# First full version of batched cross-attention with split float32r matmuls, written as five hand-synchronised engine streams that loop over the batch

A Trainium2 kernel in raw Bass, reviewed for correctness before it was run.

## The reference

~~~python
import numpy as np
import jax
import jax.numpy as jnp
def _softmax(x, axis=-1):
    return jax.nn.softmax(x, axis=axis)
def _gelu(x):
    return jax.nn.gelu(x, approximate=True)
def _silu(x):
    return jax.nn.silu(x)
def _sigmoid(x):
    return jax.nn.sigmoid(x)
def _layernorm(x, axis=-1, eps=1e-05):
    m = jnp.mean(x, axis=axis, keepdims=True)
    v = jnp.var(x, axis=axis, keepdims=True)
    return (x - m) / jnp.sqrt(v + eps)
def _scatter_add(tgt, idx, src, axis=0):
    return tgt.at[idx].add(src)
def _segment_sum(src, seg, n):
    return jax.ops.segment_sum(src, seg, n)
kernel_name = 'mk_xattn_seq_d1_seqx_r2_d3dc25'
def setup_inputs(seed: int=0):
    np.random.seed(seed)
    _w = jnp.asarray
    def _rec_inputs():
        import jax
        import jax.numpy as jnp
        _rk = jax.random.key(seed)
        x = -0.0003929 + 0.9999 * jax.random.normal(jax.random.fold_in(_rk, 1), (8, 512, 1024), jnp.float32)
        _lenS = 512 - jax.random.randint(jax.random.fold_in(_rk, 7), (8,), 0, max(1, 512 // 4) + 1, jnp.int32)
        _lenS2 = 512 - jax.random.randint(jax.random.fold_in(_rk, 8), (8,), 0, max(1, 512 // 4) + 1, jnp.int32)
        _ctx_2048P = jax.random.normal(jax.random.fold_in(_rk, 11), (8, 16, 1024), jnp.float32)
        _ctx_2048c = jax.random.dirichlet(jax.random.fold_in(_rk, 511), 0.3 * jnp.ones((16,), jnp.float32), (8, 512))
        _ctx_2048t = jnp.einsum('bsk,bkd->bsd', _ctx_2048c, _ctx_2048P)
        _ctx_2048t = _ctx_2048t * jax.lax.rsqrt(jnp.mean(jnp.square(_ctx_2048t)) + 1e-12) * 0.953939
        ctx_2048 = 2.81802e-05 + 1.00001 * (_ctx_2048t + 0.3 * jax.random.normal(jax.random.fold_in(_rk, 611), (8, 512, 1024), jnp.float32))
        return (x, ctx_2048)
    x, ctx_2048 = _rec_inputs()
    def _L0_xattn_setup():
        import jax, jax.numpy as jnp
        import numpy as np
        B, C1, C2, N = (8, 512, 512, 1024)
        D = C2 // 8
        key = jax.random.key(seed)
        ks = jax.random.split(key, 8)
        s1 = 1.0 / np.sqrt(C1)
        s2 = 1.0 / np.sqrt(C2)
        return {'x1': jax.random.normal(ks[0], (B, C1, N), jnp.float32), 'x2': jax.random.normal(ks[1], (B, C2, N), jnp.float32), 'Wq': jax.random.uniform(ks[2], (D, C1), jnp.float32, -s1, s1), 'bq': jax.random.uniform(ks[3], (D,), jnp.float32, -s1, s1), 'Wk': jax.random.uniform(ks[4], (D, C2), jnp.float32, -s2, s2), 'bk': jax.random.uniform(ks[5], (D,), jnp.float32, -s2, s2), 'Wv': jax.random.uniform(ks[6], (C1, C2), jnp.float32, -s2, s2), 'bv': jax.random.uniform(ks[7], (C1,), jnp.float32, -s2, s2)}
    _L0_xattn_all = _L0_xattn_setup()
    _L0_xattn_in = {k: v for k, v in _L0_xattn_all.items() if k in ('Wq', 'bq', 'Wk', 'bk', 'Wv', 'bv')}
    del _L0_xattn_all
    return {'x': x, 'ctx_2048': ctx_2048, 'L0_xattn_Wq': _L0_xattn_in['Wq'], 'L0_xattn_bq': _L0_xattn_in['bq'], 'L0_xattn_Wk': _L0_xattn_in['Wk'], 'L0_xattn_bk': _L0_xattn_in['bk'], 'L0_xattn_Wv': _L0_xattn_in['Wv'], 'L0_xattn_bv': _L0_xattn_in['bv']}
def reference(x, ctx_2048, L0_xattn_Wq, L0_xattn_bq, L0_xattn_Wk, L0_xattn_bk, L0_xattn_Wv, L0_xattn_bv):
    import jax
    import jax.numpy as jnp
    def _L0_xattn_ref(x1, x2, Wq, bq, Wk, bk, Wv, bv):
        import jax, jax.numpy as jnp
        import numpy as np
        B, C1, C2, N = (8, 512, 512, 1024)
        D = C2 // 8
        q = jnp.einsum('bcn,dc->bnd', x1, Wq) + bq
        k = jnp.einsum('bcn,dc->bdn', x2, Wk) + bk[:, None]
        v = jnp.einsum('bcn,dc->bdn', x2, Wv) + bv[:, None]
        attn = jax.nn.softmax(jnp.einsum('bnd,bdm->bnm', q, k), axis=2)
        attn_out = jnp.einsum('bcm,bnm->bcn', v, attn)
        return attn_out + x1
    x = _L0_xattn_ref(x, ctx_2048, L0_xattn_Wq, L0_xattn_bq, L0_xattn_Wk, L0_xattn_bk, L0_xattn_Wv, L0_xattn_bv)
    return x
_drawn_inputs = setup_inputs
def setup_inputs(seed=0):
    import zlib
    import numpy as np
    out = dict(_drawn_inputs(seed))
    spreads = {}
    factors = {'L0_xattn_bq': 2.746, 'L0_xattn_bk': 8.0}
    for name, (base, spread) in spreads.items():
        noise = np.random.default_rng([zlib.crc32(name.encode()), seed]).standard_normal(out[name].shape)
        drawn = base * np.exp(spread * noise) if base else spread * noise
        out[name] = jnp.asarray(drawn.astype(out[name].dtype))
    for name, factor in factors.items():
        out[name] = (out[name] * factor).astype(out[name].dtype)
    return out
~~~

## The kernel

A first version; none has passed the check yet.

The kernel computes the whole cross-attention block (q, k and v projections, softmax, weighted sum, residual) for eight batches. Near-fp32 accuracy comes from splitting each matmul operand into a float32r high part and a float32r remainder. Each engine runs its own loop over batches, and monotonic semaphores count free banks and ready tiles. The next batch's loads, projections and first four score tiles are interleaved with the current batch's output matmuls so that TensorE stays busy.

~~~python
from contextlib import ExitStack
import concourse.bass as bass
from concourse import mybir
F32 = mybir.dt.float32
F32R = mybir.dt.float32r
ACT = mybir.ActivationFunctionType
ALU = mybir.AluOpType
AX_X = mybir.AxisListType.X
B, C, N, D = 8, 512, 1024, 64
P = 128
KT = C // P
CT = C // P
MT = N // P
HALVES = 2
NH = N // HALVES
NT = NH // P
ST = HALVES * NT
OG = HALVES * CT
ACC = MT + OG
OUTS = 4
FREE = 2
def build(nc, x1_d, x2_d, wq_d, bq_d, wk_d, bk_d, wv_d, bv_d, out_d):
    with ExitStack() as ctx:
        def sb(name, shape, dt):
            return ctx.enter_context(nc.sbuf_tensor(name, shape, dt))
        def psum(name, shape):
            return ctx.enter_context(nc.psum_tensor(name, shape, F32))
        def sem(name):
            return ctx.enter_context(nc.semaphore(name))
        x1 = sb("x1", [P, 2 * KT * N], F32)
        x2 = sb("x2", [P, 2, N], F32)
        xs_hi = sb("xs_hi", [P, KT, N], F32R)
        xs_lo = sb("xs_lo", [P, KT, N], F32R)
        vt_hi = sb("vt_hi", [P, MT, C], F32R)
        vt_lo = sb("vt_lo", [P, MT, C], F32R)
        probs = sb("probs", [P, NT, N], F32)
        pt_hi = sb("pt_hi", [P, MT, NH], F32R)
        pt_lo = sb("pt_lo", [P, MT, NH], F32R)
        q_st = sb("q_st", [P, N], F32R)
        k_hh = sb("k_hh", [P, N], F32R)
        k_ll = sb("k_ll", [P, N], F32R)
        cross = sb("cross", [D, N], F32)
        full = sb("full", [D, N], F32)
        o_sb = sb("o_sb", [P, OUTS, NH], F32)
        wv_hi = sb("wv_hi", [P, KT, C], F32R)
        wv_lo = sb("wv_lo", [P, KT, C], F32R)
        wq_s = sb("wq_s", [P, KT, P], F32R)
        wk_s = sb("wk_s", [P, KT, P], F32R)
        ident = sb("ident", [P, P], F32)
        bias_q = sb("bias_q", [D, 1], F32)
        bias_k = sb("bias_k", [D, 1], F32)
        bias_v = sb("bias_v", [P, CT], F32)
        negmax = sb("negmax", [P, ST], F32)
        rowsum = sb("rowsum", [P, ST], F32)
        inv = sb("inv", [P, ST], F32)
        wv_raw = probs[:, 0:2, :].rearrange("p a (k c) -> p (a k) c", c=C)
        wq_raw = probs[:, 2, 0:KT * D].rearrange("p (k d) -> p k d", d=D)
        wk_raw = probs[:, 2, KT * D:2 * KT * D].rearrange("p (k d) -> p k d", d=D)
        x0_hi = vt_hi[:].rearrange("p (k a) c -> p k (a c)", k=KT)
        x0_lo = vt_lo[:].rearrange("p (k a) c -> p k (a c)", k=KT)
        acc_ps = psum("acc_ps", [P, 2, NH])
        s_ps = psum("s_ps", [P, 2, 2, NH])
        t_ps = psum("t_ps", [P, 2, NH])
        s_w = sem("s_w")
        s_wv = sem("s_wv")
        s_x1 = [sem(f"s_x1_{k}") for k in range(KT)]
        s_x2 = [sem(f"s_x2_{i}") for i in range(2)]
        s_out = [sem(f"s_out_{i}") for i in range(OUTS)]
        s_id0 = sem("s_id0")
        s_id = sem("s_id")
        s_whi = sem("s_whi")
        s_wlo = sem("s_wlo")
        s_x0hi = sem("s_x0hi")
        s_x0lo = sem("s_x0lo")
        s_xhi = sem("s_xhi")
        s_xlo = sem("s_xlo")
        s_q = sem("s_q")
        s_k = sem("s_k")
        s_cross = sem("s_cross")
        s_qsum = sem("s_qsum")
        s_ksum = sem("s_ksum")
        s_qhi = sem("s_qhi")
        s_qlo = sem("s_qlo")
        s_khi = sem("s_khi")
        s_klo = sem("s_klo")
        s_s = sem("s_s")
        s_max = sem("s_max")
        s_exp = sem("s_exp")
        s_inv = sem("s_inv")
        s_norm = sem("s_norm")
        s_t = sem("s_t")
        s_thi = sem("s_thi")
        s_tlo = sem("s_tlo")
        s_v = sem("s_v")
        s_vhi = sem("s_vhi")
        s_o = sem("s_o")
        s_acc = sem("s_acc")
        block = ctx.enter_context(nc.Block())
        def x1_tile(b, k, lo=0, n=N):
            at = (b % 2) * (KT * N) + (k * N + lo)
            return x1[:, bass.ds(at, n)]
        @block.sync
        def _(sp):
            def load_x2(b, k):
                sp.dma_start(x2[:, k % 2, :], x2_d[b, k * P:(k + 1) * P, :]).then_inc(s_x2[k % 2], 16)
            def store(b, h, c):
                g = h * CT + c
                sp.wait_ge(s_acc, b * ACC + FREE + MT + g + 1)
                sp.dma_start(out_d[b, c * P:(c + 1) * P, h * NH:(h + 1) * NH],
                             o_sb[:, g % OUTS, :]).then_inc(s_out[g % OUTS], 16)
            def batch(b, last):
                if not last:
                    nb = b + 1
                    sp.wait_ge(s_acc, b * ACC + FREE)
                    for k in range(KT):
                        sp.dma_start(x1_tile(nb, k),
                                     x1_d[nb, k * P:(k + 1) * P, :]).then_inc(s_x1[k], 16)
                    for k in range(2):
                        sp.wait_ge(s_xlo, b * 2 * KT + 3 + k)
                        load_x2(nb, k)
                for h in range(HALVES):
                    for c in range(CT):
                        store(b, h, c)
                        if not last and h == 0 and c in (1, 2):
                            sp.wait_ge(s_xlo, b * 2 * KT + 2 * KT + c)
                            load_x2(nb, 1 + c)
            for k in range(2):
                sp.dma_start(x1_tile(0, k), x1_d[0, k * P:(k + 1) * P, :]).then_inc(s_x1[k], 16)
            sp.dma_start(wq_raw, wq_d.rearrange("(k p) d -> p k d", p=P)).then_inc(s_w, 16)
            sp.dma_start(wk_raw, wk_d.rearrange("(k p) d -> p k d", p=P)).then_inc(s_w, 16)
            sp.dma_start(bias_q[:], bq_d.rearrange("(d a) -> d a", a=1)).then_inc(s_w, 16)
            sp.dma_start(bias_k[:], bk_d.rearrange("(d a) -> d a", a=1)).then_inc(s_w, 16)
            sp.dma_start(bias_v[:], bv_d.rearrange("(p c) -> p c", p=P)).then_inc(s_w, 16)
            for k in range(2, KT):
                sp.dma_start(x1_tile(0, k), x1_d[0, k * P:(k + 1) * P, :]).then_inc(s_x1[k], 16)
            load_x2(0, 0)
            load_x2(0, 1)
            sp.dma_start(wv_raw, wv_d.rearrange("(k p) c -> p k c", p=P)).then_inc(s_wv, 16)
            for k in range(2, KT):
                sp.wait_ge(s_xlo, k - 1)
                load_x2(0, k)
            with sp.Fori(0, B - 1) as b:
                batch(b, False)
            batch(B - 1, True)
            for i in range(OUTS):
                sp.wait_ge(s_out[i], 16 * (B * OG // OUTS + 1))
        @block.gpsimd
        def _(pool):
            nc.gpsimd.memset(ident[:], 0.0).then_inc(s_id0, 1)
            pool.wait_ge(s_id0, 1)
            nc.gpsimd.affine_select(out=ident[:], in_=ident[:], compare_op=ALU.not_equal, fill=1.0, base=0,
                                    pattern=[[-1, P]], channel_multiplier=1).then_inc(s_id, 1)
            def low(k, src):
                nc.gpsimd.tensor_tensor(xs_lo[:, k, :], src, xs_hi[:, k, :].bitcast(F32),
                                        ALU.subtract).then_inc(s_xlo, 1)
            for k in range(KT):
                pool.wait_ge(s_xhi, k + 1)
                low(k, x2[:, k % 2, :])
            with pool.Fori(0, B - 1) as b:
                done = b * 2 * KT + KT
                for k in range(KT):
                    pool.wait_ge(s_xhi, done + k + 1)
                    low(k, x1_tile(b + 1, k))
                for k in range(KT):
                    pool.wait_ge(s_xhi, done + KT + k + 1)
                    low(k, x2[:, k % 2, :])
        @block.scalar
        def _(act):
            def copy(out, in_):
                return nc.scalar.activation(out, in_, ACT.Copy)
            def round_x2(b, k):
                act.wait_ge(s_x2[k % 2], (b * 2 + k // 2 + 1) * 16)
                copy(xs_hi[:, k, :], x2[:, k % 2, :]).then_inc(s_xhi, 1)
            def cross_rows(slot):
                copy(cross[:], s_ps[D:2 * D, slot, :, :].rearrange("p a n -> p (a n)")).then_inc(s_cross, 1)
            def q_post(b, slot):
                act.wait_ge(s_q, b + 1)
                cross_rows(slot)
                act.wait_ge(s_qsum, b + 1)
                copy(q_st[0:D, :], full[:]).then_inc(s_qhi, 1)
            def k_post(b, slot):
                act.wait_ge(s_k, b + 1)
                act.wait_ge(s_qsum, b + 1)
                cross_rows(slot)
                act.wait_ge(s_ksum, b + 1)
                for half in range(2):
                    copy(k_hh[half * D:(half + 1) * D, :], full[:]).then_inc(s_khi, 1)
            def exp(b, t, slot):
                act.wait_ge(s_max, b * ST + t + 1)
                nc.scalar.activation(probs[:, t % NT, :], s_ps[:, slot, :, :].rearrange("p a n -> p (a n)"),
                                     ACT.Exp, bias=negmax[:, t:t + 1],
                                     accum_out=rowsum[:, t:t + 1]).then_inc(s_exp, 1)
            def v_hi(b, m):
                act.wait_ge(s_v, b * MT + m + 1)
                copy(vt_hi[:, m, :], acc_ps[:, m % 2, :]).then_inc(s_vhi, 1)
            def t_hi(b, h, m):
                act.wait_ge(s_t, b * 2 * MT + h * MT + m + 1)
                copy(pt_hi[:, m, :], t_ps[:, m % 2, :]).then_inc(s_thi, 1)
            def batch(b, last):
                nb = b + 1
                for m in range(MT):
                    v_hi(b, m)
                    if m >= 2:
                        t_hi(b, 0, m - 2)
                t_hi(b, 0, MT - 2)
                t_hi(b, 0, MT - 1)
                for i in range(NT):
                    exp(b, NT + i, i % 2)
                    if not last:
                        act.wait_ge(s_x1[i], (b + 2) * 16)
                        copy(xs_hi[:, i, :], x1_tile(nb, i)).then_inc(s_xhi, 1)
                if not last:
                    q_post(nb, 0)
                    round_x2(nb, 0)
                    round_x2(nb, 1)
                for m in range(MT):
                    t_hi(b, 1, m)
                    if not last and m in (3, 6):
                        round_x2(nb, 2 + (m == 6))
                if not last:
                    k_post(nb, 1)
                    for i in range(NT):
                        exp(nb, i, i % 2)
            act.wait_ge(s_w, 5 * 16)
            copy(wq_s[:, :, 0:D], wq_raw).then_inc(s_whi, 1)
            copy(wk_s[:, :, 0:D], wk_raw).then_inc(s_whi, 1)
            for k in range(KT):
                act.wait_ge(s_x1[k], 16)
                copy(x0_hi[:, k, :], x1_tile(0, k)).then_inc(s_x0hi, 1)
            for k in range(KT):
                round_x2(0, k)
                if k == 1:
                    act.wait_ge(s_wv, 16)
                    copy(wv_hi[:], wv_raw).then_inc(s_whi, 1)
            q_post(0, 0)
            k_post(0, 1)
            act.wait_ge(s_wlo, 3)
            for i in range(NT):
                exp(0, i, i % 2)
            with act.Fori(0, B - 1) as b:
                batch(b, False)
            batch(B - 1, True)
        @block.vector
        def _(dve):
            def sub(out, a, hi):
                return nc.vector.tensor_tensor(out, a, hi.bitcast(F32), ALU.subtract)
            def join(b, nth, bias, slot, done):
                dve.wait_ge(s_cross, b * 2 + nth + 1)
                nc.vector.scalar_tensor_tensor(
                    out=full[:], in0=s_ps[0:D, slot, :, :].rearrange("p a n -> p (a n)"), scalar=bias[:, 0:1],
                    in1=cross[:], op0=ALU.add, op1=ALU.add).then_inc(done, 1)
            def q_post(b, slot):
                join(b, 0, bias_q, slot, s_qsum)
                dve.wait_ge(s_qhi, b + 1)
                sub(q_st[D:2 * D, :], full[:], q_st[0:D, :]).then_inc(s_qlo, 1)
            def k_post(b, slot):
                dve.wait_ge(s_qlo, b + 1)
                join(b, 1, bias_k, slot, s_ksum)
                for half in range(2):
                    dve.wait_ge(s_khi, b * 2 + half + 1)
                    sub(k_ll[half * D:(half + 1) * D, :], full[:], k_hh[0:D, :]).then_inc(s_klo, 1)
            def neg_max(b, t, slot):
                dve.wait_ge(s_s, b * ST + t + 1)
                nc.vector.tensor_reduce(negmax[:, t:t + 1], s_ps[:, slot, :, :].rearrange("p a n -> p (a n)"),
                                        AX_X, ALU.max, negate=True).then_inc(s_max, 1)
            def normalise(b, t):
                dve.wait_ge(s_exp, b * ST + t + 1)
                nc.vector.reciprocal(inv[:, t:t + 1], rowsum[:, t:t + 1]).then_inc(s_inv, 1)
                dve.wait_ge(s_inv, b * ST + t + 1)
                nc.vector.tensor_scalar(probs[:, t % NT, :], probs[:, t % NT, :], inv[:, t:t + 1], None,
                                        ALU.mult).then_inc(s_norm, 1)
            def v_lo(b, m):
                dve.wait_ge(s_vhi, b * MT + m + 1)
                sub(vt_lo[:, m, :], acc_ps[:, m % 2, :], vt_hi[:, m, :]).then_inc(s_acc, 1)
            def t_lo(b, h, m):
                dve.wait_ge(s_thi, b * 2 * MT + h * MT + m + 1)
                sub(pt_lo[:, m, :], t_ps[:, m % 2, :], pt_hi[:, m, :]).then_inc(s_tlo, 1)
            def out(b, h, c):
                g = h * CT + c
                dve.wait_ge(s_o, b * OG + g + 1)
                dve.wait_ge(s_out[g % OUTS], (b * HALVES + h + 1) * 16)
                nc.vector.scalar_tensor_tensor(
                    out=o_sb[:, g % OUTS, :], in0=acc_ps[:, g % 2, :], scalar=bias_v[:, c:c + 1],
                    in1=x1_tile(b, c, h * NH, NH), op0=ALU.add, op1=ALU.add).then_inc(s_acc, 1)
            def batch(b, last):
                nb = b + 1
                for m in range(MT):
                    v_lo(b, m)
                    if m >= 2:
                        t_lo(b, 0, m - 2)
                t_lo(b, 0, MT - 2)
                t_lo(b, 0, MT - 1)
                neg_max(b, 4, 0)
                neg_max(b, 5, 1)
                normalise(b, 4)
                out(b, 0, 0)
                neg_max(b, 6, 0)
                normalise(b, 5)
                neg_max(b, 7, 1)
                normalise(b, 6)
                out(b, 0, 1)
                normalise(b, 7)
                if not last:
                    q_post(nb, 0)
                out(b, 0, 2)
                for m in range(MT - 1):
                    t_lo(b, 1, m)
                out(b, 0, 3)
                t_lo(b, 1, MT - 1)
                out(b, 1, 0)
                if not last:
                    k_post(nb, 1)
                out(b, 1, 1)
                if not last:
                    neg_max(nb, 0, 0)
                out(b, 1, 2)
                if not last:
                    neg_max(nb, 1, 1)
                    normalise(nb, 0)
                    neg_max(nb, 2, 0)
                    normalise(nb, 1)
                out(b, 1, 3)
                if not last:
                    neg_max(nb, 3, 1)
                    normalise(nb, 2)
                    normalise(nb, 3)
            for i in range(OUTS):
                nc.vector.memset(o_sb[:, i, 0:1], 0.0).then_inc(s_out[i], 16)
            nc.vector.memset(negmax[:], 0.0).then_inc(s_acc, FREE)
            nc.vector.memset(rowsum[:], 0.0).then_inc(s_tlo, FREE)
            dve.wait_ge(s_whi, 1)
            sub(wq_s[:, :, D:2 * D], wq_raw, wq_s[:, :, 0:D]).then_inc(s_wlo, 1)
            dve.wait_ge(s_whi, 2)
            sub(wk_s[:, :, D:2 * D], wk_raw, wk_s[:, :, 0:D]).then_inc(s_wlo, 1)
            for k in range(KT):
                dve.wait_ge(s_x0hi, k + 1)
                sub(x0_lo[:, k, :], x1_tile(0, k), x0_hi[:, k, :]).then_inc(s_x0lo, 1)
            dve.wait_ge(s_whi, 3)
            sub(wv_lo[:], wv_raw, wv_hi[:]).then_inc(s_wlo, 1)
            q_post(0, 0)
            k_post(0, 1)
            neg_max(0, 0, 0)
            neg_max(0, 1, 1)
            normalise(0, 0)
            neg_max(0, 2, 0)
            normalise(0, 1)
            neg_max(0, 3, 1)
            normalise(0, 2)
            normalise(0, 3)
            with dve.Fori(0, B - 1) as b:
                batch(b, False)
            batch(B - 1, True)
        @block.tensor
        def _(pe):
            def project(weights, hi, lo, slot, tiles=None):
                for k in range(KT):
                    if tiles is not None:
                        pe.wait_ge(tiles[0], tiles[1] + k)
                    for part, x in enumerate((hi, lo)):
                        for h in range(HALVES):
                            mm = nc.tensor.matmul(s_ps[:, slot, h, :], weights[:, k, :],
                                                  x[:, k, h * NH:(h + 1) * NH],
                                                  start=(k == 0 and part == 0), stop=(k == KT - 1 and part == 1))
                return mm
            def scores(b, t, slot):
                for h in range(HALVES):
                    cols = slice(h * NH, (h + 1) * NH)
                    nc.tensor.matmul(s_ps[:, slot, h, :], q_st[:, t * P:(t + 1) * P], k_hh[:, cols],
                                     start=True, stop=False)
                    mm = nc.tensor.matmul(s_ps[:, slot, h, :], q_st[:, t * P:(t + 1) * P], k_ll[:, cols],
                                          start=False, stop=True)
                mm.then_inc(s_s, 1)
            def scores_next(b, t):
                if t == 0:
                    pe.wait_ge(s_qsum, b + 1)
                    pe.wait_ge(s_qlo, b + 1)
                    pe.wait_ge(s_klo, b * 2 + 2)
                elif t == 1:
                    pe.wait_ge(s_ksum, b + 1)
                else:
                    pe.wait_ge(s_exp, b * ST + t - 1)
                scores(b, t, t % 2)
            def scores_here(b, t):
                pe.wait_ge(s_exp, b * ST + t - 1)
                scores(b, t, t % 2)
            def turn(b, h, m):
                if m == 0:
                    pe.wait_ge(s_norm, b * ST + (h + 1) * NT)
                pe.wait_ge(s_tlo, b * 2 * MT + h * MT + m + 1)
                for i in range(NT):
                    mm = nc.tensor.transpose(t_ps[:, m % 2, i * P:(i + 1) * P],
                                             probs[:, i, m * P:(m + 1) * P], ident[:])
                mm.then_inc(s_t, 1)
            def v_group(b, m):
                pe.wait_ge(s_acc, b * ACC + m + 1)
                cols = slice(m * P, (m + 1) * P)
                for k in range(KT):
                    for x, w in ((xs_hi, wv_hi), (xs_hi, wv_lo), (xs_lo, wv_hi)):
                        mm = nc.tensor.matmul(acc_ps[:, m % 2, :], x[:, k, cols], w[:, k, :],
                                              start=(k == 0 and w is wv_hi and x is xs_hi),
                                              stop=(k == KT - 1 and x is xs_lo))
                mm.then_inc(s_v, 1)
            def out_part(b, h, c, m):
                g = h * CT + c
                if m == 0:
                    pe.wait_ge(s_acc, b * ACC + MT + g + 1)
                if c == 0:
                    if h == 0 and m == MT - 1:
                        pe.wait_ge(s_acc, b * ACC + FREE + MT)
                    pe.wait_ge(s_tlo, b * 2 * MT + FREE + h * MT + m + 1)
                cols = slice(c * P, (c + 1) * P)
                for v, p in ((vt_hi, pt_hi), (vt_hi, pt_lo), (vt_lo, pt_hi)):
                    mm = nc.tensor.matmul(acc_ps[:, g % 2, :], v[:, m, cols], p[:, m, :],
                                          start=(m == 0 and v is vt_hi and p is pt_hi),
                                          stop=(m == MT - 1 and v is vt_lo))
                if m == MT - 1:
                    mm.then_inc(s_o, 1)
            def q_next(b):
                pe.wait_ge(s_exp, b * ST - 1)
                pe.wait_ge(s_xlo, b * 2 * KT)
                project(wq_s, xs_hi, xs_lo, 0).then_inc(s_q, 1)
            def k_next(b):
                pe.wait_ge(s_exp, b * ST)
                pe.wait_ge(s_xlo, b * 2 * KT + KT)
                project(wk_s, xs_hi, xs_lo, 1).then_inc(s_k, 1)
            def batch(b, last):
                nb = b + 1
                for m in range(MT):
                    v_group(b, m)
                    if m >= 2:
                        turn(b, 0, m - 2)
                turn(b, 0, MT - 2)
                turn(b, 0, MT - 1)
                for c in range(CT):
                    for m in range(MT):
                        if c < 2 and m % 4 == 0:
                            scores_here(b, NT + 2 * c + m // 4)
                        if c == 2 and m == 0 and not last:
                            q_next(nb)
                        out_part(b, 0, c, m)
                        if c == CT - 1:
                            turn(b, 1, m)
                for c in range(CT):
                    for m in range(MT):
                        if not last:
                            if c == 1 and m == 0:
                                k_next(nb)
                            if (c, m) in ((2, 4), (3, 0), (3, 4)):
                                scores_next(nb, 2 * c + m // 4 - 5)
                        out_part(b, 1, c, m)
                if not last:
                    scores_next(nb, 3)
            pe.wait_ge(s_id, 1)
            pe.wait_ge(s_wlo, 1)
            project(wq_s, x0_hi, x0_lo, 0, (s_x0lo, 1)).then_inc(s_q, 1)
            pe.wait_ge(s_wlo, 2)
            project(wk_s, xs_hi, xs_lo, 1, (s_xlo, 1)).then_inc(s_k, 1)
            for t in range(NT):
                scores_next(0, t)
            pe.wait_ge(s_wlo, 3)
            with pe.Fori(0, B - 1) as b:
                batch(b, False)
            batch(B - 1, True)
_INS = ["x", "ctx_2048", "L0_xattn_Wq", "L0_xattn_bq", "L0_xattn_Wk", "L0_xattn_bk", "L0_xattn_Wv", "L0_xattn_bv"]
def kernel(**inputs):
    import numpy as _np
    import concourse.bacc as _bacc
    from concourse import mybir as _mybir
    from concourse.bass_utils import run_bass_kernel_spmd as _run
    nc = _bacc.Bacc("TRN2", target_bir_lowering=False, num_devices=1)
    arrays, args = {}, []
    for name in _INS:
        a = _np.asarray(inputs[name])
        if a.ndim == 2:
            a = a.T
        if name == "L0_xattn_bv":
            a = a.reshape(CT, P).T.reshape(C)
        a = _np.ascontiguousarray(a)
        arrays[f"in_{name}_dram"] = a
        args.append(nc.dram_tensor(f"in_{name}_dram", a.shape, _mybir.dt.from_np(a.dtype), kind="ExternalInput").ap())
    out = nc.dram_tensor("out_dram", (B, C, N), F32, kind="ExternalOutput").ap()
    build(nc, *args, out)
    r = _run(nc, [arrays], core_ids=[0])
    return r.results[0]["out_dram"]
~~~

## The check

The check is the build for the chip, then a run in the instruction-level simulator with its race detector on. The run must end, and the outputs must be finite and agree with the reference within bounds. The ways it can end:

A. it passes
B. a data race: two accesses to the same memory (SBUF, PSUM or DRAM) that nothing orders, a PSUM bank conflict among them
C. a semaphore race: a wait that different increments can meet, or an increment or clear that is not ordered with a wait and can change what the wait sees
D. deadlock or hang: instructions wait on each other for ever, whether the build finds the cycle, the simulator stops, or the run times out
E. NaN or inf turns up in an output or on the way
F. wrong values: finite, but they differ from the reference by more than the check allows
G. a read of memory that was never written or still holds another tile's data, or an access out of bounds
H. the build refuses the kernel: no space, an operand or instruction that the hardware rules do not allow, or a check of the builder such as low-precision accumulation
I. the chip stops the program with an error

## The review, before the run

**Space.** SBUF adds up to about 205.5 KB per partition: `x1` 32 KiB, seven 16 KiB buffers, and the rest smaller. The usable limit is about 208 KiB (212,992 B), so it fits. PSUM is 2 + 4 + 2 banks, exactly eight. Each matmul writes one 512-column bank.

**`acc_ps`.** `s_acc` starts at `FREE` = 2 and gains 16 per batch, all from DVE in order.
- `v_group(b,m)` waits for 16b+m+1. That is `v_lo(b,m-2)`, or `out` g=6 and g=7 of the previous batch when m is 0 or 1.
- `out_part` waits for 16b+9+g. That is `v_lo(b,6)` for g=0, `v_lo(b,7)` for g=1, and `out(g-2)` after that.
- The extra wait at `h == 0 and m == MT - 1` covers `vt_lo[:, 7]`.

**`t_ps` and `pt_*`.** `s_tlo` also starts at 2, and `turn` waits for the `t_lo` two steps back. `pt_hi[:, m]` for half 1 is rewritten only after `turn(b,1,m)`. PE issues that after `out_part(b,0,3,m)`, the last reader.

**`s_ps`.**
- `scores_here` for t waits for exp(t-2).
- `q_next` waits for 8·nb-1, which is exp(b,6), the last user of slot 0. `k_next` waits for exp(b,7).
- Scores for the next batch wait on `s_qsum`, `s_qlo` and `s_klo`.
- ACT and DVE never read one bank together: `join` follows `s_cross`, exp follows `s_max`, and each low part follows its high part.

**`xs_hi`/`xs_lo`, `x2`.** ACT overwrites x2 data with the next x1 only after all eight `s_v` waits, and overwrites x1 with x2 only after `s_q`. `s_xlo` for x2(b,k) equals 8b+k+1 and for x1(nb,k) equals 8b+5+k. The SP waits 8b+3+k and 8b+8+c match the tile being replaced.

**`x1` and DMA semaphores.** Parity buffers are reloaded after all of the previous batch's `out` calls. At b=0 the SP wait on `s_acc` is trivial. SP has already waited for `s_xlo` ≥ 2, though, and ACT gets there only past every `s_x1[k]` wait. So two loads never share one `s_x1[k]` in flight. `s_w` has five DMAs in flight but is waited on only at the total, 80.

**`probs`.** The staged weights are released by `act.wait_ge(s_wlo, 3)`. The second half's exp follows `t_hi(b,0,7)`, and the next batch's exp follows `t_hi(b,1,7)`.

**`full`, `cross`, `q_st`, `k_*`.** The `s_qlo`, `s_qsum`, `s_ksum` and `s_khi` waits close each reuse within a batch, including those within one engine. `inv` has its own wait.

**Output slots.** The DVE memset gives 16 and each slot gets 16 stores, so the final wait of 272 is exact.

**Progress.** The tightest stretch is DVE `q_post(nb)` before `out(b,0,2)` and `t_lo(b,1,0)`. `q_post` needs `q_next`, hence pool's x1 remainders, ACT's copies, exp(b,7), and scores 7, which PE issued at c=1, m=4. ACT's `round_x2(nb,2)` needs SP past store(b,0,1), which DVE has already produced. No cycle was found. The last batch drops both sides of every next-batch exchange.

**Layout.** Transposed weights, the `bias_v` permutation, the stacked 64+64 projection rows and the half/tile indices all agree with the reference. Adding `bv` at the end is valid because each row of probabilities sums to one. Start flags open one group per bank. Two-tensor DVE operations take one PSUM input at most, and SBUF inputs start in the same quadrant.

**Numerics.** The scores keep all four split products; v and the output keep three. The maximum is subtracted before exp.

**Least trust.** The priming memset, `.then_inc(s_out[i], 16)`, comes from a compute engine on a semaphore that DMA later increments. The Trainium skill, in "DMA: Bandwidth & Descriptors", advises a dedicated semaphore that is zero at first DMA use. The values are ordered (memset, `out`, store). GpSimd writing F32R and the register expression `(b % 2)` in slices carry the same kind of risk.

Chances: A 64%, B 7%, C 4%, D 4%, E 1%, F 6%, G 2%, H 11%, I 1%.

Forecast: A.

## The result

The version passed the check.

## Why

The pass fits the count of waits below. No earlier try and no run with a part left out is shown, so every "slip" here is reasoning from the code and is not run.

**Accumulator banks.** Two banks of `acc_ps` serve both v tiles and output tiles. One counter, `s_acc`, gains `FREE` = 2 from a memset and then 8 + 8 per batch, all from DVE. `pe.wait_ge(s_acc, b * ACC + m + 1)` for m = 2 needs 16b + 3, which is `v_lo(b,0)`, the last reader of bank 0. With one less, 16b + 2 is reached without any `v_lo` of the batch, and PE could restart the bank before ACT and DVE had read it. Without the primed 2, `v_group(0,0)` would wait for a count that only `v_lo(0,0)` could raise. `v_lo(0,0)` itself needs `v_group(0,0)`, so the kernel would hang.

**Probability tiles.** `pt_hi[:, m]` and `pt_lo[:, m]` are single-buffered across the halves. PE issues `out_part(b, 0, c, m)` and only then, at the last c, `turn(b, 1, m)`. ACT refills after `s_t`, and DVE after `s_thi`. With those two PE lines swapped, the refill would not be ordered after the last first-half read.

**Transpose banks.** `pe.wait_ge(s_tlo, b * 2 * MT + h * MT + m + 1)` with the primed 2 names `t_lo` two steps back, the last reader of that `t_ps` bank. From m = 2 on, one less would leave that read unordered; for m = 0 and 1 the `s_tlo` waits of `out_part` already cover it.

**Staged x2.** In batch 0 the first two x2 loads for batch 1 wait for `s_xlo` ≥ 3 and 4, the remainders of tiles 2 and 3. The prologue has waited only for 2. With an offset of 2 instead of 3, the first load could enter slot 0 with tile 2 unread, and could share `s_x2[0]` with a load still in flight.

**Output slots.** `(b * HALVES + h + 1) * 16` counts the primed 16 plus every earlier store of that slot. Without the `h` term, the second half would overwrite `o_sb` while the first half's store might still be reading it. Eight batches give 16 stores per slot, so the final 272 is exact.

**Same-engine read after write.** `reciprocal` feeds `inv` to the next `tensor_scalar` as a per-partition scalar. `dve.wait_ge(s_inv, b * ST + t + 1)` separates them. The Trainium skill, "VectorE: DVE Perf Modes", reports a scalar read of this kind, measured after a `tensor_reduce`, as stale on silicon without a wait or an intervening DVE operation.

**Score slots.** `q_next` needs exp(b,6) and `k_next` needs exp(b,7), the last readers of slots 0 and 1. Scores from tile 2 of a batch on wait for the exp two tiles back.

**Values.** `q_st` stacks high and low parts, and `k_hh` and `k_ll` repeat theirs, so the two accumulating 128-row matmuls sum all four products. Each accumulation group starts with `start=True` in its own bank.

**Redundant waits.** Some waits repeat an order that already holds. `sp.wait_ge(s_acc, b * ACC + FREE)` asks for 16b + 2, which from b = 1 on is the value that the previous batch's last store already waited for. `q_next` also waits for the last x1 remainder, which ACT enables only after issuing exp(b,7).

**Not settled.** The run does not show which waits are needed, how close the result came to the bounds, or whether the detector would accept in-order issue on one engine in place of a wait such as the one on `s_inv`.

## On a chip

The pass does not show float32r rounding or the exp table's error on silicon; the Trainium skill, "ScalarE: Activation LUTs", measures exp up to 165 ULP off on part of its range. The "VectorE: DVE Perf Modes" page also warns that dense semaphore increments from several engines can deadlock trn2. Every ScalarE, VectorE and GpSimd compute instruction of this kernel increments a semaphore, and no chip run is shown.

## The review in hindsight

The forecast was right. The deciding step was to turn each shared counter into the instruction that raises it, for example "`out_part` waits for 16b+9+g. That is `v_lo(b,6)` for g=0, `v_lo(b,7)` for g=1, and `out(g-2)` after that." The same was done for `s_tlo`, `s_xlo` and `s_exp`.

The trivial wait at b = 0 was followed further than its own line. The review found that the prologue's `s_xlo` waits keep two loads of one `s_x1[k]` from being in flight together. The progress check followed the chain that it called the tightest, from `q_post(nb)` back through `q_next`, Pool, ACT and the score tiles.

The places named as least trusted were the 16 added by a memset to a semaphore that DMA later increments, GpSimd writing F32R, and the `(b % 2)` register expression. All three got through the build and the simulator. The code alone could not settle those questions, so keeping H at 11% was reasonable.

One small limit is that the review lists waits as the cover without saying which are already implied by an engine's program order. That does not affect the forecast.

## What to carry to other kernels

When one counter guards several reuses of a bank, write down its value after each increment and check that every wait names the last reader of that bank, including the first use of each bank, which the primed value alone releases. Check the first trip of a loop against the prologue's waits separately, because a wait that is redundant later may be the only guard there. For single-buffered tiles, check that the producer's trigger is issued after the last consumer on the in-order engine. On VectorE, look for a wait on the writer's own completion between writing a per-partition scalar and using it.
